# Re-interleaving the feed-forward chunk pipeline across the scalar, vector and tensor engines

A Trainium2 kernel in raw Bass, reviewed for correctness before it was run.

## The reference

~~~python
import numpy as np
import jax
import jax.numpy as jnp
def _softmax(x, axis=-1):
    return jax.nn.softmax(x, axis=axis)
def _gelu(x):
    return jax.nn.gelu(x, approximate=True)
def _silu(x):
    return jax.nn.silu(x)
def _sigmoid(x):
    return jax.nn.sigmoid(x)
def _layernorm(x, axis=-1, eps=1e-05):
    m = jnp.mean(x, axis=axis, keepdims=True)
    v = jnp.var(x, axis=axis, keepdims=True)
    return (x - m) / jnp.sqrt(v + eps)
def _scatter_add(tgt, idx, src, axis=0):
    return tgt.at[idx].add(src)
def _segment_sum(src, seg, n):
    return jax.ops.segment_sum(src, seg, n)
kernel_name = 'mk_seq_postln_d1_jaxref_r8_9871b7'
def setup_inputs(seed: int=0):
    np.random.seed(seed)
    _w = jnp.asarray
    def _L0_attn_setup():
        import jax, jax.numpy as jnp
        import numpy as np
        N_LAYER = 12
        N_HEAD = 16
        N_EMBD = 128
        key = jax.random.key(seed)
        k0, k1, k2 = jax.random.split(key, 3)
        B, T, C = (4, 256, N_EMBD)
        inputs_embeds = jax.random.normal(k0, (B, T, C), dtype=jnp.float32)
        Wqkv = jax.random.normal(k1, (N_LAYER, 3 * C, C), dtype=jnp.float32) * 0.0002
        bqkv = jnp.zeros((N_LAYER, 3 * C), dtype=jnp.float32)
        Wproj = jax.random.normal(k2, (N_LAYER, C, C), dtype=jnp.float32) * 0.0002
        bproj = jnp.zeros((N_LAYER, C), dtype=jnp.float32)
        return {'inputs_embeds': inputs_embeds, 'Wqkv': Wqkv, 'bqkv': bqkv, 'Wproj': Wproj, 'bproj': bproj}
    _L0_attn_in = _L0_attn_setup()
    def _L0_ffn_setup():
        import jax, jax.numpy as jnp
        import numpy as np
        DIM = 128
        HIDDEN = 384
        SCALE = 1.0 / 127.0
        def _dequant(w_int, dtype):
            return w_int.astype(dtype) * jnp.asarray(SCALE, dtype)
        key = jax.random.key(seed)
        k_x, k_g, k_u, k_d = jax.random.split(key, 4)
        x = jax.random.normal(k_x, (4, 256, DIM), dtype=jnp.float32)
        w_gate = jax.random.randint(k_g, (HIDDEN, DIM), -127, 128, dtype=jnp.int32)
        w_up = jax.random.randint(k_u, (HIDDEN, DIM), -127, 128, dtype=jnp.int32)
        w_down = jax.random.randint(k_d, (DIM, HIDDEN), -127, 128, dtype=jnp.int32)
        return {'x': x, 'w_gate': w_gate, 'w_up': w_up, 'w_down': w_down}
    _L0_ffn_in = _L0_ffn_setup()
    _d = {'L0_attn_inputs_embeds': _L0_attn_in['inputs_embeds'], 'L0_attn_Wqkv': _L0_attn_in['Wqkv'], 'L0_attn_bqkv': _L0_attn_in['bqkv'], 'L0_attn_Wproj': _L0_attn_in['Wproj'], 'L0_attn_bproj': _L0_attn_in['bproj'], 'L0_ffn_w_gate': _L0_ffn_in['w_gate'], 'L0_ffn_w_up': _L0_ffn_in['w_up'], 'L0_ffn_w_down': _L0_ffn_in['w_down']}
    _x0 = _d['L0_attn_inputs_embeds']
    _d['L0_attn_inputs_embeds'] = jax.random.normal(jax.random.fold_in(jax.random.key(seed), 1), (16, 256, 128), dtype=_x0.dtype)
    del _x0
    return _d
def reference(L0_attn_inputs_embeds, L0_attn_Wqkv, L0_attn_bqkv, L0_attn_Wproj, L0_attn_bproj, L0_ffn_w_gate, L0_ffn_w_up, L0_ffn_w_down):
    def _L0_attn_ref(inputs_embeds, Wqkv, bqkv, Wproj, bproj):
        import jax, jax.numpy as jnp
        import numpy as np
        N_LAYER = 12
        N_HEAD = 16
        N_EMBD = 128
        B, T, C = inputs_embeds.shape
        H = N_HEAD
        D = C // H
        scale = 1.0 / np.sqrt(D).astype(np.float32)
        x = inputs_embeds
        for i in range(N_LAYER):
            qkv = x @ Wqkv[i].T + bqkv[i]
            q, k, v = jnp.split(qkv, 3, axis=-1)
            q = q.reshape(B, T, H, D).transpose(0, 2, 1, 3)
            k = k.reshape(B, T, H, D).transpose(0, 2, 1, 3)
            v = v.reshape(B, T, H, D).transpose(0, 2, 1, 3)
            att = jnp.einsum('bhqd,bhkd->bhqk', q, k) * scale
            y = jnp.einsum('bhqk,bhkd->bhqd', att, v)
            y = y.transpose(0, 2, 1, 3).reshape(B, T, C)
            x = y @ Wproj[i].T + bproj[i] + x
        return x
    def _L0_ffn_ref(x, w_gate, w_up, w_down):
        import jax, jax.numpy as jnp
        import numpy as np
        DIM = 128
        HIDDEN = 384
        SCALE = 1.0 / 127.0
        def _dequant(w_int, dtype):
            return w_int.astype(dtype) * jnp.asarray(SCALE, dtype)
        wg = _dequant(w_gate, x.dtype)
        wu = _dequant(w_up, x.dtype)
        wd = _dequant(w_down, x.dtype)
        gate = jnp.einsum('bsd,hd->bsh', x, wg)
        up = jnp.einsum('bsd,hd->bsh', x, wu)
        h = jax.nn.silu(gate) * up
        return jnp.einsum('bsh,dh->bsd', h, wd)
    x = L0_attn_inputs_embeds
    x = _layernorm(x + _L0_attn_ref(x, L0_attn_Wqkv, L0_attn_bqkv, L0_attn_Wproj, L0_attn_bproj), axis=-1)
    x = _layernorm(x + _L0_ffn_ref(x, L0_ffn_w_gate, L0_ffn_w_up, L0_ffn_w_down), axis=-1)
    return x
_drawn_inputs = setup_inputs
def setup_inputs(seed=0):
    import zlib
    import numpy as np
    out = dict(_drawn_inputs(seed))
    spreads = {'L0_attn_bqkv': (0.0, 0.8), 'L0_attn_bproj': (0.0, 0.1)}
    factors = {'L0_attn_Wqkv': 8.0, 'L0_attn_Wproj': 8.0}
    for name, (base, spread) in spreads.items():
        noise = np.random.default_rng([zlib.crc32(name.encode()), seed]).standard_normal(out[name].shape)
        drawn = base * np.exp(spread * noise) if base else spread * noise
        out[name] = jnp.asarray(drawn.astype(out[name].dtype))
    for name, factor in factors.items():
        out[name] = (out[name] * factor).astype(out[name].dtype)
    return out
~~~

## The kernel before

This version passed the check below.

Parts that the change does not touch are left out, as marked.

~~~python
from contextlib import ExitStack
import numpy as np
import concourse.bass as bass
from concourse import mybir
F32 = mybir.dt.float32
F32R = mybir.dt.float32r
I32 = mybir.dt.int32
ALU = mybir.AluOpType
ACT = mybir.ActivationFunctionType
AX_X = mybir.AxisListType.X
P = 128
LAYERS = 12
BATCHES = 16
T = 256
HEADS = 16
HEAD = P // HEADS
QUAD = 32
QUADS = P // QUAD
GROUPS = 4
GB = BATCHES // GROUPS
PAIRS = BATCHES // 2
HIDDEN = 384
HC = HIDDEN // P
TILES = BATCHES * T // P
CT = 4
CHUNKS = TILES // CT
EPS = 1e-5
WARM_START = 7
FW_LAYER = 1
LOW_LAYER = 6
WHOLE = 1
SPLIT = BATCHES - WHOLE
STEPS = GROUPS + 1
REST = (GROUPS - 1) * P
SPREAD_LAYER = 3
SCALE_ATT = float(np.float32(1.0) / np.sqrt(np.float32(HEAD)))
SCALE_W = float(np.float32(1.0 / 127.0))
SCALE_HID = SCALE_W * SCALE_W
H1_BUFS = 4
WQ, WK, WV, WP = 0, QUADS * P, (QUADS + 1) * P, (QUADS + 2) * P
BQ = (QUADS + 3) * P
BK, BV, BP = BQ + QUAD, BQ + QUAD + P, BQ + QUAD + 2 * P
WCOLS = BP + 1
C_ID, C_PROJ, C_BLK, C_HOT = 0, P, 2 * P, 2 * P + QUAD
C_ONE = C_HOT + GB
C_OWN = C_ONE + 1
C_LOW = C_OWN + 1
CCOLS = C_LOW + 1
S_H, S_MU, S_B, SCOLS = 0, P, P + 2, 2 * P + 2
def build(nc, x_tok, x_chan, weights, ffn_weights, consts, out):
    x_v = x_tok.rearrange("p (t c) -> p t c", t=TILES)
    out_v = out.rearrange("(n t p) c -> n p t c", p=P, t=CT)
    with ExitStack() as ctx:
        def sb(name, shape, dt=F32):
            return ctx.enter_context(nc.sbuf_tensor(name, shape, dt))
        def sem(name):
            return ctx.enter_context(nc.semaphore(name))
        ps = ctx.enter_context(nc.psum_tensor("ps", [P, 8, 512], F32))
        WARM_BANK = 7
        S_FIRST, S_REST = slice(0, 4), slice(4, 8)
        N_BANKS = slice(0, 4)
        GK_BANKS = (2, 3, 0, 1)
        ROWS_BANK = 4
        M_BANKS = (6, 7, 4, 5)
        H_BANKS = (4, 5, 6, 7)
        SHIFT_BANK = 7
        B_WHOLE_BANK = 6
        PAIR_BANKS = (slice(2, 4), slice(0, 2), slice(4, 6), slice(6, 8))
        A_BANKS = (4, 5, 3, 2)
        NUB_FIRST_BANK, NU_ROWS_BANK, NU_PART_BANK = 6, 2, 5
        NUB_BANKS = (4, 5, 6, 7)
        Z_FIRST_BANKS = (7, 4)
        Z_BANK, HT_BANK, DOWN_BANK = 0, 1, 2
        LAST_DOWN_BANKS = (0, 1)
        GATE_BANKS, UP_BANKS = (4, 6, 3), (5, 7, 4)
# ... lines 76 to 283 left out
        def z_bank(n, t):
            return Z_FIRST_BANKS[t // 2] if n == 0 else Z_BANK
        def by_group(part):
            return part.rearrange("p (g b) k -> p g k b", b=GB)
        def pair_banks(e):
# ... lines 289 to 324 left out
        def _(pool):
# ... lines 326 to 404 left out
            pool.wait_ge(o_ready, 1)
            for h, ready in ((0, rstd1_half_ready), (1, rstd1_ready)):
                pool.wait_ge(var1_ready, halves[h].stop)
                nc.gpsimd.tensor_tensor(rstd1[:, halves[h]], var1[:, halves[h]], minus_half[:, halves[h]], ALU.pow).then_inc(ready, 1)
# ... lines 409 to 419 left out
        def _(act):
# ... lines 421 to 429 left out
            def layer(s, at, last, first):
# ... lines 431 to 433 left out
                act.wait_ge(w_in[s], at(8, 16 - 8 * s))
                if not first:
                    act.wait_ge(n_done, at(1, 0))
                nc.scalar.copy(wq_hi[:, :], w[:, s, WQ:WQ + QUADS * P]).then_inc(wq_hi_ready, 1)
                if at(1, 0) == FW_LAYER:
                    act.wait_ge(fw_in, 16)
                    nc.scalar.copy(fw[:, 0:2 * HIDDEN], fw_int[:, 0:2 * HIDDEN]).then_inc(ffn_chain, 1)
                if at(1, 0) == FW_LAYER + 1:
                    act.wait_ge(ffn_chain, 1)
                    nc.scalar.copy(wgu_hi[:, 0:2 * HIDDEN], fw[:, 0:2 * HIDDEN]).then_inc(ffn_chain, 1)
                if at(1, 0) == FW_LAYER + 2:
                    nc.scalar.copy(fw[:, 2 * HIDDEN:], fw_int[:, 2 * HIDDEN:]).then_inc(ffn_chain, 1)
                    act.wait_ge(ffn_chain, 3)
                    nc.scalar.copy(wgu_hi[:, 2 * HIDDEN:], fw[:, 2 * HIDDEN:]).then_inc(ffn_chain, 1)
                act.wait_ge(s_done, at(2, 1))
                nc.scalar.copy(s_rows[:, 0:2, :], ps[:, S_FIRST, 0:P][:, 0:2, :]).then_inc(s_low_half_ready, 1)
                act.wait_ge(s_done, at(2, 2))
                for i in range(QUADS - 1):
                    nc.scalar.copy(s_hi[:, i, :], ps[:, S_REST.start + i, 0:REST]).then_inc(s_hi_ready, 1)
                if not first:
                    act.wait_ge(b_whole_done, at(WHOLE, 0))
                    nc.scalar.copy(b_whole[:, :, :], ps[:, B_WHOLE_BANK, 0:WHOLE * P].rearrange("p (b c) -> p b c", b=WHOLE))\
                        .then_inc(b_whole_ready, WHOLE)
                if last:
                    return
                def step_high(g):
                    act.wait_ge(step_ready, at(STEPS, g + 2))
# ... lines 461 to 482 left out
            def nub_copy(g):
                if g == 0:
                    act.wait_ge(nub_done, 2)
                    nc.scalar.copy(nu_b[:, 2:GB, :], products(NUB_BANKS[0])[:, 2:GB, :]).then_inc(nub_ready, 1)
                else:
                    nc.scalar.copy(group(nu_b, g), products(NUB_BANKS[g])).then_inc(nub_ready, 1)
            def norm1(n):
                if n:
                    act.wait_ge(rstd1_ready, n + 1)
                if n >= H1_BUFS:
                    act.wait_ge(y_ready, n - H1_BUFS + 2)
                for t in range(CT):
                    if n == 0 and t % 2 == 0:
                        act.wait_ge(rstd1_ready if t else rstd1_half_ready, 1)
                    nc.scalar.activation(h1[:, n % H1_BUFS, t, :], z[:, n % 2, t, :], ACT.Copy, scale=rstd1[:, t:t + 1])\
                        .then_inc(h1_ready, 1)
            def ht_copy(n):
                act.wait_ge(ht_done, n + 1)
                nc.scalar.copy(ht_hi[:, :], ps[:, HT_BANK, :]).then_inc(ht_hi_ready, 1)
            def gate(n, j):
                act.wait_ge(gate_done, n * HC + (j + 1))
                nc.scalar.activation(sg[:, j, :], ps[:, GATE_BANKS[j], :], ACT.Silu, scale=SCALE_W).then_inc(silu_ready, 1)
            def hid_high(n, j):
                act.wait_ge(hid_ready, n * HC + (HC + j + 1))
                if n >= 2:
                    act.wait_ge(down_t_done, n - 1)
                nc.scalar.copy(hid_hi[:, n % 2, j, :], hid[:, j, :]).then_inc(hid_hi_ready, 1)
            def down_copy(n):
                act.wait_ge(down_t_done, n + 1)
                if n:
                    act.wait_ge(down_done, n)
                nc.scalar.copy(down_t, ps[:, DOWN_BANK, :]).then_inc(down_t_ready, 1)
            def chunk(c):
                last = c == CHUNKS - 1
                gate(c, 0)
                gate(c, 1)
                if not last:
                    norm1(c + 1)
                gate(c, 2)
                if not last:
                    ht_copy(c + 1)
                    hid_high(c, 0)
                if c:
                    down_copy(c - 1)
                if not last:
                    hid_high(c, 1)
                    hid_high(c, 2)
            act.wait_ge(nub_done, 1)
            nc.scalar.copy(nu_b[:, 0:2, :], products(NUB_FIRST_BANK)[:, 0:2, :]).then_inc(nub_ready, 1)
            act.wait_ge(nu_part_done, 1)
            for b in range(GB):
                nc.scalar.activation(nu_part_own[:, b, :], ps[:, NU_PART_BANK, 0:P], ACT.Copy, scale=one_hot[:, b:b + 1])\
                    .then_inc(nu_part_own_ready, 1)
            norm1(0)
            ht_copy(0)
            for g in range(GROUPS):
                nub_copy(g)
            for c in range(CHUNKS):
                chunk(c)
            t = CT - 1
            act.wait_ge(rstd2_ready, CHUNKS + 1)
            nc.scalar.activation(o_last[:, t, :], y[:, t, :], ACT.Copy, scale=rstd2[:, t:t + 1]).then_inc(o_last_ready, 1)
            act.wait_ge(o_last_ready, 1)
            act.dma_start(out_v[CHUNKS - 1][:, t, :], o_last[:, t, :]).then_inc(out_done, 16)
        @block.vector
        def _(dve):
            dve.wait_ge(cst_in, 16)
            nc.vector.tensor_copy(state_hi[:, :, S_B:S_B + P], ident.unsqueeze(1).to_broadcast([P, BATCHES, P])).then_inc(b_set, 1)
            nc.vector.tensor_copy(b_whole[:, :, :], ident.unsqueeze(1).to_broadcast([P, WHOLE, P])).then_inc(b_whole_ready, WHOLE)
            nc.vector.memset(var1[:, :], 0.0).then_inc(hid_ready, HC)
            dve.wait_ge(gram_copied, PAIRS)
            dve.wait_ge(zeros_set, 4)
# ... lines 555 to 567 left out
            def layer(s, at, last, first):
                if not first:
                    dve.wait_ge(mu_ready, at(PAIRS, PAIRS))
                    nc.vector.tensor_copy(means_hi[:, :], means[:, :]).then_inc(means_hi_ready, 1)
# ... lines 572 to 591 left out
                if at(1, 0) == LOW_LAYER:
                    dve.wait_ge(ffn_w_ready, 2)
                    nc.vector.tensor_reduce(low_most[:, :], wgu_lo[:].bitcast(F32), AX_X, ALU.max,
                                            apply_absolute_value=True).then_inc(low_most_ready, 1)
                if at(1, 0) == LOW_LAYER + 2:
# ... lines 597 to 608 left out
                if last:
                    nc.vector.tensor_tensor(twice(nu_means), means_by_group[:, :, 0:1, :].to_broadcast([P, GROUPS, 2, GB]),
                                            means_by_group[:, :, 1:2, :].to_broadcast([P, GROUPS, 2, GB]),
                                            ALU.subtract).then_inc(nu_means_ready, 1)
                if not last:
                    nc.vector.tensor_copy(by_group(state_hi[:, :, S_MU:S_B]), means_by_group).then_inc(mu_hi_set, 1)
                    dve.wait_ge(mu_hi_set, at(1, 1))
# ... lines 616 to 628 left out
                def low_of_s(i):
                    if i < QUADS - 1:
                        dve.wait_ge(s_hi_ready, at(QUADS - 1, i + 1))
                    else:
                        dve.wait_ge(s_hi_last_ready, at(1, 1))
                    nc.vector.tensor_tensor(s_lo[:, i, :], ps[:, S_REST.start + i, 0:REST], s_hi[:, i, :].bitcast(F32),
                                            ALU.subtract).then_inc(s_lo_ready, 1)
                def add_identity(g, batches=range(GB)):
                    own = slice(batches[0], batches[-1] + 1)
                    dve.wait_ge(n_done, at(1, 1))
                    if g == GROUPS - 1 and not first:
                        dve.wait_ge(b_whole_done, at(WHOLE, 0))
                    nc.vector.tensor_tensor(group(step, g)[:, own, :], ps[:, N_BANKS, P * g:P * (g + 1)][:, own, :],
                                            (project if last else ident).unsqueeze(1).to_broadcast([P, len(batches), P]),
                                            ALU.add).then_inc(step_ready, 1)
                for g in range(GROUPS):
# ... lines 645 to 658 left out
                if last:
# ... lines 660 to 664 left out
                    add_identity(3)
                    return
                add_identity(1)
                take_shift()
# ... lines 669 to 688 left out
            def z_part(c, n, slot):
                dve.wait_ge(z_done, n + 1)
                nc.vector.tensor_tensor(
                    z[:, slot].rearrange("p (b t) c -> p b t c", b=2),
                    ps[:, Z_BANK, :].rearrange("p (b t c) -> p b t c", b=2, t=2),
                    nu_b[:, bass.ds(c * 2, 2), :].unsqueeze(2).to_broadcast([P, 2, 2, P]), ALU.add).then_inc(z_ready, 1)
            def var_part(n, tile, ready, y_first, square, var, var_ready):
                dve.wait_ge(ready, n + y_first)
                for t in range(CT):
                    nc.vector.tensor_tensor_reduce(out=square[:, t, :], in0=tile[:, t, :], in1=tile[:, t, :], scale=1.0 / P,
                                                   scalar=EPS, op0=ALU.mult, op1=ALU.add,
                                                   accum_out=var[:, t:t + 1]).then_inc(var_ready, 1)
            def var1_part(n, slot):
                var_part(n, z[:, slot], z_ready, 1, sq, var1, var1_ready)
            def ht_part(n):
                dve.wait_ge(ht_hi_ready, n + 1)
                nc.vector.tensor_tensor(ht_lo[:, :], ps[:, HT_BANK, :], ht_hi[:, :].bitcast(F32),
                                        ALU.subtract).then_inc(ht_lo_ready, 1)
            def hid_part(n, j):
                dve.wait_ge(silu_ready, n * HC + (j + 1))
                dve.wait_ge(up_done, n * HC + (j + 1))
                if n and j < HC - 1:
                    dve.wait_ge(hid_lo_first_ready, (HC - 1) * (n - 1) + j + 1)
                nc.vector.scalar_tensor_tensor(hid[:, j, :], ps[:, UP_BANKS[j], :], SCALE_HID, sg[:, j, :],
                                               ALU.mult, ALU.mult).then_inc(hid_ready, 1)
            def hid_low_last(n):
                j = HC - 1
                dve.wait_ge(hid_hi_ready, n * HC + (j + 1))
                nc.vector.tensor_tensor(hid_lo[:, n % 2, j, :], hid[:, j, :], hid_hi[:, n % 2, j, :].bitcast(F32),
                                        ALU.subtract).then_inc(hid_lo_last_ready, 1)
            def y_part(n):
                dve.wait_ge(down_done, n + 1)
                dve.wait_ge(o_ready, n + 1)
                nc.vector.tensor_tensor(y[:, :, :], ps[:, DOWN_BANK, :].rearrange("p (t c) -> p t c", t=CT), h1[:, n % H1_BUFS],
                                        ALU.add).then_inc(y_ready, 1)
            def var2_part(n):
                var_part(n, y, y_ready, 2, sq2, var2, var2_ready)
            def chunk(c):
                if 1 <= c < CHUNKS - 1:
                    dve.wait_ge(rstd1_ready, c + 1)
                    var1_part(c + 1, (c + 1) % 2)
                if c >= 2:
                    y_part(c - 2)
                hid_part(c, 0)
                hid_part(c, 1)
                if c >= 2:
                    var2_part(c - 2)
                hid_part(c, 2)
                if c < CHUNKS - 1:
                    ht_part(c + 1)
                    hid_low_last(c)
                if c < CHUNKS - 2:
                    z_part(c + 2, c + 2, c % 2)
            dve.wait_ge(nub_ready, 1)
            for b, done, ready in ((0, z_half_done, z_half_ready), (1, z_done, z_ready)):
                two = range(2 * b, 2 * b + 2)
                dve.wait_ge(done, 1)
                nc.vector.tensor_tensor(
                    z[:, 0, 2 * b:2 * b + 2, :], ps[:, Z_FIRST_BANKS[b], 2 * P * b:2 * P * (b + 1)].rearrange("p (t c) -> p t c", t=2),
                    nu_b[:, b:b + 1, :].to_broadcast([P, 2, P]), ALU.add).then_inc(ready, 1)
                dve.wait_ge(ready, 1)
                for t in two:
                    nc.vector.tensor_tensor_reduce(out=sq[:, t, :], in0=z[:, 0, t, :], in1=z[:, 0, t, :], scale=1.0 / P,
                                                   scalar=EPS, op0=ALU.mult, op1=ALU.add,
                                                   accum_out=var1[:, t:t + 1]).then_inc(var1_ready, 1)
            dve.wait_ge(nu_rows_done, 1)
            dve.wait_ge(nu_part_own_ready, GB)
            for b in range(GB):
                nc.vector.scalar_tensor_tensor(nu_own[:, b, :], one_product(NU_ROWS_BANK, b), one_hot[:, b:b + 1],
                                               nu_part_own[:, b, :], ALU.mult, ALU.add).then_inc(nu_own_ready, 1)
            a_part(1)
            dve.wait_ge(nu_hi_ready, 1)
            nc.vector.scalar_tensor_tensor(nu_split[:, :, :], nu_hi[:].bitcast(F32), low_rows, nu_own[:, :, :],
                                           ALU.mult, ALU.add).then_inc(nu_split_ready, 1)
            a_part(2)
            ht_part(0)
            dve.wait_ge(nub_ready, 2)
            z_part(1, 1, 1)
            dve.wait_ge(rstd1_ready, 1)
            var1_part(1, 1)
            a_part(3)
            dve.wait_ge(nub_ready, 1 + GROUPS)
# ... lines 771 to 773 left out
            y_part(CHUNKS - 2)
            var2_part(CHUNKS - 2)
            last_slot, parts = (CHUNKS - 1) % H1_BUFS, [range(CT)[part] for part in halves]
            for h in range(2):
                dve.wait_ge(down_done, CHUNKS + h)
# ... lines 779 to 781 left out
                dve.wait_ge(y_ready, CHUNKS + 1 + h)
                for t in parts[h]:
                    nc.vector.tensor_tensor_reduce(out=sq2[:, t, :], in0=y[:, t, :], in1=y[:, t, :], scale=1.0 / P,
                                                   scalar=EPS, op0=ALU.mult, op1=ALU.add,
                                                   accum_out=var2[:, t:t + 1]).then_inc(var2_ready, 1)
            for h in range(2):
                dve.wait_ge(rstd2_ready, CHUNKS + h)
                part = scaled[h]
                nc.vector.tensor_tensor(
                    o_last[:, part, :], y[:, part, :],
                    rstd2[:, part].unsqueeze(2).to_broadcast([P, part.stop - part.start, P]), ALU.mult).then_inc(o_ready, 1)
        @block.tensor
        def _(pe):
            def three_pass(dst, l_hi, l_lo, r_hi, r_lo):
                nc.tensor.matmul(dst, l_hi, r_hi, start=True, stop=False)
                nc.tensor.matmul(dst, l_hi, r_lo, start=False, stop=False)
                return nc.tensor.matmul(dst, l_lo, r_hi, start=False, stop=True)
            def keep_warm(count):
                for _ in range(count):
                    nc.tensor.matmul(ps[:, WARM_BANK, 0:P], zeros, zeros, start=True, stop=True)
            keep_warm(WARM_START)
            for pair in range(PAIRS):
                pe.wait_ge(x_in[pair], 16 if pair else 32)
                for k in range(2):
                    for part in range(2):
                        t = 2 * (2 * pair + k) + part
                        last = nc.tensor.matmul(ps[:, pair, k * (P + 1):(k + 1) * (P + 1)], xt[:, t, 0:P], xt[:, t, :],
                                                start=part == 0, stop=part == 1)
                last.then_inc(gram_done, 1)
            def shift_stage(s, n):
# ... lines 812 to 818 left out
            def layer(s, at, last_layer, first):
                def gk_stage(g, pairs=(0, 1)):
# ... lines 821 to 826 left out
                    for b in range(GB * g + 2 * pairs[0], GB * g + 2 * pairs[-1] + 2):
                        last = nc.tensor.matmul(one_product(GK_BANKS[g], b), gram_raw[:, b, 0:P] if first else gram[:, b, :],
                                                w[:, s, WK:WK + P], start=True, stop=True)
                    if 1 in pairs:
                        last.then_inc(gk_done, 1)
                def m_means():
                    for i in range(GROUPS):
                        for q in range(QUADS):
                            own, r = slice(QUAD * i, QUAD * (i + 1)), slice(QUAD * q, QUAD * (q + 1))
                            nc.tensor.matmul(ps[r, M_BANKS[i], 0:P], rows[own, P + QUAD * q:P + QUAD * (q + 1)],
                                             kdiag[own, :, r], start=True, stop=False)
                def m_tokens(g):
                    pe.wait_ge(gk_ready, at(GROUPS, g + 1))
                    for q in range(QUADS):
                        r = slice(QUAD * q, QUAD * (q + 1))
                        last = nc.tensor.matmul(ps[r, M_BANKS[g], 0:P], w[:, s, WV + QUAD * q:WV + QUAD * (q + 1)],
                                                gk[:, GB * g:GB * (g + 1), r], start=False, stop=True)
                    last.then_inc(m_done, 1)
                def rows_stage():
                    rows_out = ps[:, ROWS_BANK, 0:2 * P]
                    if first:
                        pe.wait_ge(mu_ready, PAIRS)
                        nc.tensor.matmul(rows_out, means[:, :], w[:, s, WK:WK + 2 * P], start=True, stop=True).then_inc(mean_done, 1)
                        return
                    pe.wait_ge(means_hi_ready, at(1, 0))
                    pe.wait_ge(wkv_lo_ready, at(1, 0))
                    nc.tensor.matmul(rows_out, means_hi[:, :], wkv_hi[:, :], start=True, stop=False)
                    nc.tensor.matmul(rows_out, means_hi[:, :], wkv_lo[:, :], start=False, stop=False)
                    pe.wait_ge(means_lo_ready, at(1, 0))
                    nc.tensor.matmul(rows_out, means_lo[:, :], wkv_hi[:, :], start=False, stop=True).then_inc(mean_done, 1)
                def s_stage(groups, banks, takes):
                    pe.wait_ge(m_ready, at(GROUPS, takes))
# ... lines 859 to 882 left out
                def n_rest():
                    def one_pass(left, right, i, first_pass=False, last_pass=False):
                        for k in range(QUADS):
                            r = slice(QUAD * k, QUAD * (k + 1))
# ... lines 887 to 898 left out
                    for i in range(QUADS):
                        pe.wait_ge(s_lo_ready, at(QUADS, i + 1))
                        done = one_pass(wq_hi, s_lo, i, last_pass=i == QUADS - 1)
                    done.then_inc(n_done, 1)
                pe.wait_ge(w_in[s], at(8, 16 - 8 * s))
                gk_stage(0)
# ... lines 905 to 907 left out
                gk_stage(1, pairs=(1,))
                if not first:
                    rows_stage()
                gk_stage(2)
# ... lines 912 to 922 left out
                n_rest()
                if not first:
                    b_whole_stage()
                shift_stage(s, at(1, 1))
                if last_layer:
                    return
                for g in range(GROUPS):
                    if H_BANKS[g] == B_WHOLE_BANK and not first:
                        pe.wait_ge(b_whole_ready, at(WHOLE, WHOLE))
                    if H_BANKS[g] == SHIFT_BANK:
                        pe.wait_ge(shift_ready, at(1, 1))
                    for b in range(GB * g, GB * (g + 1)):
                        if g == 0 and b % 2 == 0:
                            pe.wait_ge(step_ready, at(STEPS, b // 2 + 1))
                        elif b % GB == 0:
                            pe.wait_ge(step_ready, at(STEPS, g + 2))
                        last = nc.tensor.matmul(one_product(H_BANKS[g], b), gram_raw[:, b, 0:P] if first else gram[:, b, :],
                                                step[:, b, :], start=True, stop=True)
                    last.then_inc(h_done, 1)
# ... lines 942 to 963 left out
            def a_stage(g):
                pe.wait_ge(bsum_ready, g + 1)
                for b in range(GB * g, GB * (g + 1)):
                    if g == 0 and b % 2 == 0:
                        pe.wait_ge(step_ready, STEPS * (LAYERS - 1) + b // 2 + 1)
                    left = b_whole[:, b - SPLIT, :] if b >= SPLIT else bsum[:, b, :]
                    last = nc.tensor.matmul(one_product(A_BANKS[g], b), left, step[:, b, :], start=True, stop=True)
                last.then_inc(a_done, 1)
            def nub_first():
                for b in range(2):
                    nc.tensor.matmul(one_product(NUB_FIRST_BANK, b), mu_column(b).to_broadcast([P, P]), step[:, b, :],
                                     start=b == 0, stop=False)
                pe.wait_ge(nu_part_ready, 1)
                for b in range(2):
                    last = nc.tensor.matmul(one_product(NUB_FIRST_BANK, b), nu_column(b).to_broadcast([P, P]), project,
                                            start=False, stop=b == 1)
                last.then_inc(nub_done, 1)
            def nu_part_rows():
                nc.tensor.matmul(ps[:, NU_PART_BANK, 0:P], nu_part[:, :], project, start=True, stop=True).then_inc(nu_part_done, 1)
            def nu_rows():
                for g in range(GROUPS):
                    r = slice(QUAD * g, QUAD * (g + 1))
                    last = nc.tensor.matmul(ps[r, NU_ROWS_BANK, :].rearrange("p (b c) -> p b c", b=GB), nu_means[:, r],
                                            group(step, g), start=True, stop=True)
                last.then_inc(nu_rows_done, 1)
            def nub_stage():
                pe.wait_ge(own_spread_ready, 1)
                pe.wait_ge(nu_split_ready, 1)
                for g in range(GROUPS):
                    r = slice(QUAD * g, QUAD * (g + 1))
                    last = nc.tensor.matmul(products(NUB_BANKS[g]), own_spread[r, :], nu_split[r, :, :], start=True, stop=True)
                last.then_inc(nub_done, 1)
            def z_stage(n, tokens=range(CT)):
                pe.wait_ge(xchan_in[n], 16)
                for t in tokens:
                    last = nc.tensor.matmul(
                        ps[:, z_bank(n, t), P * t:P * (t + 1)], xchan[:, CT * P * n + P * t:CT * P * n + P * (t + 1)],
                        a_cent[:, 2 * n + t // 2, :], start=True, stop=True)
                    if n == 0 and t == 1:
                        last.then_inc(z_half_done, 1)
                if CT - 1 in tokens:
                    last.then_inc(z_done, 1)
            def ht_stage(n):
                for t in range(CT):
                    pe.wait_ge(h1_ready, n * CT + (t + 1))
                    last = nc.tensor.transpose(ps[:, HT_BANK, P * t:P * (t + 1)], h1[:, n % H1_BUFS, t, :], ident)
                last.then_inc(ht_done, 1)
            def gate_stage(n, j, low, spread):
                for part, bank, done in ((0, GATE_BANKS[j], gate_done), (1, UP_BANKS[j], up_done)):
                    if spread and bank in NUB_BANKS[1:]:
                        pe.wait_ge(nub_ready, 2 + NUB_BANKS.index(bank))
                    if part == 1 and j == HC - 1:
                        pe.wait_ge(silu_ready, n * HC + 1)
                    elif part == 0 and j == 0:
                        pe.wait_ge(hid_ready, n * HC + HC)
                    col = slice(HIDDEN * part + P * j, HIDDEN * part + P * (j + 1))
                    if low:
                        three_pass(ps[:, bank, :], wgu_hi[:, col], wgu_lo[:, col], ht_hi[:, :], ht_lo[:, :])\
                            .then_inc(done, 1)
                    else:
                        nc.tensor.matmul(ps[:, bank, :], wgu_hi[:, col], ht_hi[:, :], start=True, stop=False)
                        nc.tensor.matmul(ps[:, bank, :], wgu_hi[:, col], ht_lo[:, :], start=False, stop=True)\
                            .then_inc(done, 1)
            def down_t_stage(n, low):
                out = ps[:, DOWN_BANK, :]
                pe.wait_ge(y_ready, n + 1)
                def of(part, j):
                    return part[:, 2 * HIDDEN + P * j:2 * HIDDEN + P * (j + 1)]
                for j in range(HC):
                    pe.wait_ge(hid_hi_ready, n * HC + (j + 1))
                    nc.tensor.matmul(out, of(wgu_hi, j), hid_hi[:, n % 2, j, :], start=j == 0, stop=False)
                    if low:
                        nc.tensor.matmul(out, of(wgu_lo, j), hid_hi[:, n % 2, j, :], start=False, stop=False)
                for j in range(HC):
                    if j < HC - 1:
                        pe.wait_ge(hid_lo_first_ready, (HC - 1) * n + j + 1)
                    else:
                        pe.wait_ge(hid_lo_last_ready, n + 1)
                    last = nc.tensor.matmul(out, of(wgu_hi, j), hid_lo[:, n % 2, j, :], start=False, stop=j == HC - 1)
                last.then_inc(down_t_done, 1)
            def down_back_stage(n):
                pe.wait_ge(down_t_ready, n + 1)
                for t in range(CT):
                    last = nc.tensor.matmul(ps[:, DOWN_BANK, P * t:P * (t + 1)], down_t[:, P * t:P * (t + 1)], project,
                                            start=True, stop=True)
                last.then_inc(down_done, 1)
            def last_down_stage():
                n = CHUNKS - 1
                def products_of(j, tokens, first=(), final=()):
                    pe.wait_ge(hid_ready, n * HC + (HC + j + 1))
                    for t in tokens:
                        last = nc.tensor.matmul(ps[:, LAST_DOWN_BANKS[t // 2], P * t:P * (t + 1)], hid[:, j, P * t:P * (t + 1)],
                                                wd[:, j, :], start=t in first, stop=t in final)
                    return last
                products_of(0, (0, 1, 2), first=(0, 2))
                products_of(1, (0, 1))
                products_of(2, (0, 1), final=(1,)).then_inc(down_done, 1)
                products_of(0, (3,))
                products_of(1, (2, 3))
                products_of(2, (2, 3), final=(3,)).then_inc(down_done, 1)
            a_stage(0)
            pe.wait_ge(b_whole_ready, WHOLE * LAYERS)
            pe.wait_ge(nu_means_ready, 1)
            nub_first()
            nu_part_rows()
            pe.wait_ge(a_ready, 1)
            z_stage(0)
            pe.wait_ge(step_ready, STEPS * LAYERS)
            nu_rows()
            pe.wait_ge(nu_part_own_ready, GB)
            a_stage(1)
            a_stage(2)
            z_stage(1, range(CT // 2))
            ht_stage(0)
            z_stage(1, range(CT // 2, CT))
            pe.wait_ge(a_ready, 2)
            nub_stage()
            pe.wait_ge(a_ready, 3)
            a_stage(3)
            pe.wait_ge(nub_ready, 2)
            def chunk(c, low):
                pe.wait_ge(ht_lo_ready, c + 1)
                for j in range(HC):
                    gate_stage(c, j, low, spread=not low and c == 0)
                if c == 0:
                    pe.wait_ge(z_ready, 2)
                    z_stage(2)
                    ht_stage(1)
                    return
                if c + 1 < CHUNKS:
                    ht_stage(c + 1)
                down_t_stage(c - 1, low)
                if c + 2 < CHUNKS:
                    pe.wait_ge(z_ready, c + 2)
                    z_stage(c + 2)
                down_back_stage(c - 1)
                if c == CHUNKS - 1:
                    last_down_stage()
            def chunks(low):
                if low:
                    pe.wait_ge(nub_ready, 1 + GROUPS)
                    pe.wait_ge(a_ready, GROUPS)
                for c in range(CHUNKS):
                    chunk(c, low)
            with nc.If(low_part[0] == 0):
                chunks(False)
            with nc.Else():
                chunks(True)
def lay_out(x, wqkv, bqkv, wproj, bproj, w_gate, w_up, w_down):
    f = np.float32
    wts = np.empty((LAYERS, P, WCOLS), f)
    for r in range(QUADS):
        wts[:, :, WQ + P * r:WQ + P * (r + 1)] = np.tile(wqkv[:, QUAD * r:QUAD * (r + 1)], (1, QUADS, 1))
    wts[:, :, WK:WK + P] = wqkv[:, P:2 * P].transpose(0, 2, 1)
    wts[:, :, WV:WV + P] = wqkv[:, 2 * P:3 * P].transpose(0, 2, 1)
    wts[:, :, WP:WP + P] = wproj.transpose(0, 2, 1)
    wts[:, :, BQ:BQ + QUAD] = 0
    for h in range(HEADS):
        rows, col = slice(HEAD * h, HEAD * (h + 1)), BQ + HEAD * (h % (QUAD // HEAD))
        wts[:, rows, col:col + HEAD] = bqkv[:, None, rows]
    wts[:, :, BK:BP] = 0
    for g in range(GROUPS):
        wts[:, QUAD * g:QUAD * g + GB, BK:BP] = bqkv[:, None, P:]
    wts[:, :, BP] = bproj
    ffn = np.concatenate([w_gate.T, w_up.T, w_down.T.reshape(HC, P, P).transpose(1, 0, 2).reshape(P, HIDDEN)], axis=1)
    cst = np.zeros((P, CCOLS), f)
    cst[:, C_ID:C_ID + P] = np.eye(P)
# ... lines 1131 to 1144 left out
    x_tok[:, :, 0:P] = flat.reshape(TILES, P, P).transpose(1, 0, 2)
    return {
        "x_tok": x_tok.reshape(P, TILES * (P + 1)),
        "x_chan": np.ascontiguousarray(flat.T),
# ... lines 1149 to 1152 left out
def kernel(L0_attn_inputs_embeds, L0_attn_Wqkv, L0_attn_bqkv, L0_attn_Wproj, L0_attn_bproj,
# ... lines 1154 to 1156 left out
    arrays = lay_out(*(np.asarray(a) for a in (
        L0_attn_inputs_embeds, L0_attn_Wqkv, L0_attn_bqkv, L0_attn_Wproj, L0_attn_bproj,
        L0_ffn_w_gate, L0_ffn_w_up, L0_ffn_w_down)))
    nc = bacc.Bacc("TRN2", target_bir_lowering=False, num_devices=1)
    args = [nc.dram_tensor(n, a.shape, mybir.dt.from_np(a.dtype), kind="ExternalInput").ap() for n, a in arrays.items()]
    args.append(nc.dram_tensor("out", (BATCHES * T, P), F32, kind="ExternalOutput").ap())
    build(nc, *args)
    r = run_bass_kernel_spmd(nc, [arrays], core_ids=[0])
    return r.results[0]["out"].reshape(BATCHES, T, P)
~~~

## The change

The change reorders the steady-state loop over the eight feed-forward chunks so that the tensor engine has fewer gaps. The down projection of chunk c-1 is split into a high and a low pass and threaded between the gate/up products of chunk c. The z product of chunk c+2 moves to the head of the chunk, and the transpose for chunk c+1 sits between the last gate and the last up product. The scalar and vector queues are reordered to match, with the first variance taken one chunk earlier and the second directly after its residual sum.

~~~diff
--- before.py
+++ after.py
@@ -514,18 +514,21 @@
                 nc.scalar.copy(down_t, ps[:, DOWN_BANK, :]).then_inc(down_t_ready, 1)
             def chunk(c):
                 last = c == CHUNKS - 1
                 gate(c, 0)
-                gate(c, 1)
+                if c == 0:
+                    gate(c, 1)
                 if not last:
                     norm1(c + 1)
+                if c:
+                    gate(c, 1)
+                if not last:
+                    hid_high(c, 0)
+                if c:
+                    down_copy(c - 1)
                 gate(c, 2)
                 if not last:
                     ht_copy(c + 1)
-                    hid_high(c, 0)
-                if c:
-                    down_copy(c - 1)
-                if not last:
                     hid_high(c, 1)
                     hid_high(c, 2)
             act.wait_ge(nub_done, 1)
             nc.scalar.copy(nu_b[:, 0:2, :], products(NUB_FIRST_BANK)[:, 0:2, :]).then_inc(nub_ready, 1)
@@ -723,23 +726,23 @@
                                         ALU.add).then_inc(y_ready, 1)
             def var2_part(n):
                 var_part(n, y, y_ready, 2, sq2, var2, var2_ready)
             def chunk(c):
-                if 1 <= c < CHUNKS - 1:
-                    dve.wait_ge(rstd1_ready, c + 1)
-                    var1_part(c + 1, (c + 1) % 2)
+                if c:
+                    ht_part(c)
                 if c >= 2:
                     y_part(c - 2)
+                    var2_part(c - 2)
+                if c:
+                    hid_low_last(c - 1)
                 hid_part(c, 0)
-                hid_part(c, 1)
-                if c >= 2:
-                    var2_part(c - 2)
-                hid_part(c, 2)
-                if c < CHUNKS - 1:
-                    ht_part(c + 1)
-                    hid_low_last(c)
                 if c < CHUNKS - 2:
                     z_part(c + 2, c + 2, c % 2)
+                hid_part(c, 1)
+                if c < CHUNKS - 2:
+                    dve.wait_ge(rstd1_ready, c + 2)
+                    var1_part(c + 2, c % 2)
+                hid_part(c, 2)
             dve.wait_ge(nub_ready, 1)
             for b, done, ready in ((0, z_half_done, z_half_ready), (1, z_done, z_ready)):
                 two = range(2 * b, 2 * b + 2)
                 dve.wait_ge(done, 1)
@@ -1007,10 +1010,11 @@
                 for t in range(CT):
                     pe.wait_ge(h1_ready, n * CT + (t + 1))
                     last = nc.tensor.transpose(ps[:, HT_BANK, P * t:P * (t + 1)], h1[:, n % H1_BUFS, t, :], ident)
                 last.then_inc(ht_done, 1)
-            def gate_stage(n, j, low, spread):
-                for part, bank, done in ((0, GATE_BANKS[j], gate_done), (1, UP_BANKS[j], up_done)):
+            def gate_stage(n, j, low, spread, parts=(0, 1)):
+                for part in parts:
+                    bank, done = ((GATE_BANKS[j], gate_done), (UP_BANKS[j], up_done))[part]
                     if spread and bank in NUB_BANKS[1:]:
                         pe.wait_ge(nub_ready, 2 + NUB_BANKS.index(bank))
                     if part == 1 and j == HC - 1:
                         pe.wait_ge(silu_ready, n * HC + 1)
@@ -1023,24 +1027,26 @@
                     else:
                         nc.tensor.matmul(ps[:, bank, :], wgu_hi[:, col], ht_hi[:, :], start=True, stop=False)
                         nc.tensor.matmul(ps[:, bank, :], wgu_hi[:, col], ht_lo[:, :], start=False, stop=True)\
                             .then_inc(done, 1)
-            def down_t_stage(n, low):
+            def of_down(part, j):
+                return part[:, 2 * HIDDEN + P * j:2 * HIDDEN + P * (j + 1)]
+            def down_t_high(n, low):
                 out = ps[:, DOWN_BANK, :]
                 pe.wait_ge(y_ready, n + 1)
-                def of(part, j):
-                    return part[:, 2 * HIDDEN + P * j:2 * HIDDEN + P * (j + 1)]
                 for j in range(HC):
                     pe.wait_ge(hid_hi_ready, n * HC + (j + 1))
-                    nc.tensor.matmul(out, of(wgu_hi, j), hid_hi[:, n % 2, j, :], start=j == 0, stop=False)
+                    nc.tensor.matmul(out, of_down(wgu_hi, j), hid_hi[:, n % 2, j, :], start=j == 0, stop=False)
                     if low:
-                        nc.tensor.matmul(out, of(wgu_lo, j), hid_hi[:, n % 2, j, :], start=False, stop=False)
+                        nc.tensor.matmul(out, of_down(wgu_lo, j), hid_hi[:, n % 2, j, :], start=False, stop=False)
+            def down_t_low(n):
                 for j in range(HC):
                     if j < HC - 1:
                         pe.wait_ge(hid_lo_first_ready, (HC - 1) * n + j + 1)
                     else:
                         pe.wait_ge(hid_lo_last_ready, n + 1)
-                    last = nc.tensor.matmul(out, of(wgu_hi, j), hid_lo[:, n % 2, j, :], start=False, stop=j == HC - 1)
+                    last = nc.tensor.matmul(ps[:, DOWN_BANK, :], of_down(wgu_hi, j), hid_lo[:, n % 2, j, :],
+                                            start=False, stop=j == HC - 1)
                 last.then_inc(down_t_done, 1)
             def down_back_stage(n):
                 pe.wait_ge(down_t_ready, n + 1)
                 for t in range(CT):
@@ -1081,23 +1087,30 @@
             pe.wait_ge(a_ready, 3)
             a_stage(3)
             pe.wait_ge(nub_ready, 2)
             def chunk(c, low):
-                pe.wait_ge(ht_lo_ready, c + 1)
-                for j in range(HC):
-                    gate_stage(c, j, low, spread=not low and c == 0)
-                if c == 0:
-                    pe.wait_ge(z_ready, 2)
-                    z_stage(2)
-                    ht_stage(1)
-                    return
-                if c + 1 < CHUNKS:
-                    ht_stage(c + 1)
-                down_t_stage(c - 1, low)
-                if c + 2 < CHUNKS:
+                spread = not low and c == 0
+                if 1 <= c < CHUNKS - 2:
                     pe.wait_ge(z_ready, c + 2)
                     z_stage(c + 2)
-                down_back_stage(c - 1)
+                pe.wait_ge(ht_lo_ready, c + 1)
+                gate_stage(c, 0, low, spread)
+                if c:
+                    down_t_high(c - 1, low)
+                gate_stage(c, 1, low, spread)
+                if c:
+                    down_t_low(c - 1)
+                else:
+                    pe.wait_ge(z_ready, c + 2)
+                    z_stage(c + 2)
+                gate_stage(c, 2, low, spread, parts=(0,))
+                if 1 <= c < CHUNKS - 1:
+                    ht_stage(c + 1)
+                gate_stage(c, 2, low, spread, parts=(1,))
+                if c:
+                    down_back_stage(c - 1)
+                else:
+                    ht_stage(c + 1)
                 if c == CHUNKS - 1:
                     last_down_stage()
             def chunks(low):
                 if low:
~~~

## The check

The check is the build for the chip, then a run in the instruction-level simulator with its race detector on. The run must end, and the outputs must be finite and agree with the reference within bounds. The ways it can end:

A. it passes
B. a data race: two accesses to the same memory (SBUF, PSUM or DRAM) that nothing orders, a PSUM bank conflict among them
C. a semaphore race: a wait that different increments can meet, or an increment or clear that is not ordered with a wait and can change what the wait sees
D. deadlock or hang: instructions wait on each other for ever, whether the build finds the cycle, the simulator stops, or the run times out
E. NaN or inf turns up in an output or on the way
F. wrong values: finite, but they differ from the reference by more than the check allows
G. a read of memory that was never written or still holds another tile's data, or an access out of bounds
H. the build refuses the kernel: no space, an operand or instruction that the hardware rules do not allow, or a check of the builder such as low-precision accumulation
I. the chip stops the program with an error

## The review, before the run

CHUNKS is 8 and HC is 3. `hid_ready` starts at 3, and `y_ready` evidently starts at 1.

**`ht_hi`, the place that deserves the least trust.** It is one buffer, always used as `ht_hi[:, :]`. ACT writes it in `ht_copy(n)`, whose only wait is `act.wait_ge(ht_done, n + 1)`. PE reads it in every `gate_stage`. Before the change, `ht_stage(c + 1)` followed all of chunk c's gate and up products. `ht_done` therefore also meant that PE had finished with the old `ht_hi`.

For 1 <= c < 7, PE now runs `gate_stage(c, 2, ..., parts=(0,))`, then `ht_stage(c + 1)`, then `gate_stage(c, 2, ..., parts=(1,))`. That last stage still reads `ht_hi[:, :]` of chunk c.

Take c = 1:
- `ht_stage(2)` brings `ht_done` to 3, which is exactly what `ht_copy(2)` waits for.
- ACT's preceding `gate(1, 2)` waits `gate_done >= 6`, which comes from the gate product, not the up product.
- PE's own wait before the up product, `silu_ready >= 4`, was met by `gate(1, 0)` and orders nothing later on ACT.
- `up_done` reaches ACT only through `hid_part(1, 2)` and `hid_high(1, 2)`, both after `ht_copy(2)`.

ACT's overwrite and PE's read are therefore unordered. ACT may often be late, because it first finishes a 512-column Silu, but no semaphore guarantees that. If they overlap, the third up slab mixes two chunks. Chunk 0 keeps its transpose last and is safe.

**`ht_lo`.** It is safe. `ht_part(c+1)` follows `hid_part(c, 2)` on DVE, which waits `up_done >= 3c+3`.

**HT_BANK.** It is safe. PE waits `ht_lo_ready >= c+1`, so DVE and ACT have read it before `ht_stage(c+1)`.

**Z_BANK and `z`.** `z_stage(c+2)` waits `z_ready >= c+2`, meaning `z_part(c+1)` is done. `z_part(c+2)` overwrites the slot read by `norm1(c)`. It follows `hid_part(c, 0)`, whose `silu_ready` wait covers that earlier ACT work.

**`var1`.** `var1_part(c+2)` waits `rstd1_ready >= c+2`, so Pool has consumed the previous variance.

**`rstd1`.** For c >= 1, `gate(c, 1)` follows `norm1(c+1)`, so `hid_part(c, 1)` implies the old `rstd1` was read. For c = 0 the order is reversed. Safety there needs Pool's omitted code to wait on `h1_ready` or on later ACT work, which makes it a second suspicion of the same kind.

**DOWN_BANK.** `down_t_high(c-1)` waits `y_ready >= c`, so `y_part(c-2)` has read the bank. `down_back_stage` waits `down_t_ready`. The accumulation stays open across gate products, which use other banks (3 to 7), so its written-bits survive.

**Gate and up banks.** Bank 4 is shared by gate 0 and up 2, and is guarded by `silu_ready >= 3c+1`. Reuse across chunks is guarded by `hid_ready >= 3c+3`.

**`hid`, `hid_hi`, `hid_lo`, `h1`.** The waits on `hid_lo_first_ready`, `down_t_done` and `y_ready` still cover each reuse but that of `hid[:, 2, :]`. For that one, `hid_part(c, 2)` on DVE waits `up_done >= 3c+3`, and on PE that up product follows `down_t_low(c-1)`, which waits for `hid_low_last(c-1)` through `hid_lo_last_ready`.

**Deadlock.** PE's `down_t_high(c-1)` needs `hid_high(c-1, 2)` and `y_part(c-2)`, which depend only on PE work from chunk c-1. ACT's `down_copy(c-1)` needs `down_t_low(c-1)`, which precedes gate 2 on PE. `hid_high(c, 0)` needs `hid_part(c, 0)`, which among chunk c's gate and up products needs only gate/up 0. Pool sees `var1` and `var2` earlier than before. No cycle appears.

**Tail.** Chunk 7 issues neither a z nor a transpose stage. `down_done` reaches 7 before `last_down_stage`, and banks 0 and 1 are drained by then.

**Shapes, space, numerics.** Operands and tiles are unchanged. The high-then-low accumulation order is the same as before.

Chances: A 7%, B 85%, C 2%, D 3%, E 0.5%, F 1.5%, G 0.4%, H 0.4%, I 0.2%.

Forecast: B

## The result

The version failed with a data race.

~~~text
RaceCondition: Single-core race (core 0)
WRITE(ht_hi) without proper synchronization with prior op READ(ht_hi) which is PE instruction #2400, but this WRITE is only synchronized with PE instructions through #2399.
Prior Instruction I-5663 :  PE Matmult wait:S[silu_ready]>=4 out=[dt.float32@ps_set+2048:[[4096, 128], [1, 512]]] in=[dt.float32r@ht_hi_set:[[512, 128], [1, 512]], dt.float32r@wgu_hi_set+640:[[1152, 128], [1, 128]]] start_tensor_calc=True stop_tensor_calc=False tile_size=(128, 128) tile_position=(0, 0) 
Current Instruction I-1183 : ACT TensorCopy wait:S[ht_done]>=3 out=[dt.float32r@ht_hi_set:[[512, 128], [1, 512]]] in=[dt.float32@ps_set+512:[[4096, 128], [1, 512]]]  update:S[ht_hi_ready]++1
~~~

## The repair

A later version passed the same check. Against the failing version:

~~~diff
--- before.py
+++ after.py
@@ -492,18 +492,20 @@
                 if n >= H1_BUFS:
                     act.wait_ge(y_ready, n - H1_BUFS + 2)
                 for t in range(CT):
                     if n == 0 and t % 2 == 0:
                         act.wait_ge(rstd1_ready if t else rstd1_half_ready, 1)
                     nc.scalar.activation(h1[:, n % H1_BUFS, t, :], z[:, n % 2, t, :], ACT.Copy, scale=rstd1[:, t:t + 1])\
                         .then_inc(h1_ready, 1)
             def ht_copy(n):
                 act.wait_ge(ht_done, n + 1)
+                if n:
+                    act.wait_ge(up_done, n * HC)
                 nc.scalar.copy(ht_hi[:, :], ps[:, HT_BANK, :]).then_inc(ht_hi_ready, 1)
             def gate(n, j):
                 act.wait_ge(gate_done, n * HC + (j + 1))
                 nc.scalar.activation(sg[:, j, :], ps[:, GATE_BANKS[j], :], ACT.Silu, scale=SCALE_W).then_inc(silu_ready, 1)
             def hid_high(n, j):
                 act.wait_ge(hid_ready, n * HC + (HC + j + 1))
                 if n >= 2:
                     act.wait_ge(down_t_done, n - 1)
                 nc.scalar.copy(hid_hi[:, n % 2, j, :], hid[:, j, :]).then_inc(hid_hi_ready, 1)
~~~

## Why

The fault lies between the tensor queue and the scalar queue, over the single buffer `ht_hi`. PE reads it in every gate and up product. ACT overwrites it in `ht_copy(n)`, whose only wait in the failing version is `act.wait_ge(ht_done, n + 1)`.

Before the change, PE ran `gate_stage` for all three `j` and only then `ht_stage(c + 1)`. PE finishes its matmuls in program order. The `ht_done` increment from the last transpose therefore also told ACT that every reader of the old `ht_hi` was finished. That second meaning was not written in any line.

The change splits the last stage. For 1 <= c < 7, PE now runs `gate_stage(c, 2, low, spread, parts=(0,))`, then `ht_stage(c + 1)`, then `gate_stage(c, 2, low, spread, parts=(1,))`. The up product comes after the transposes and still reads `ht_hi[:, :]` of chunk c, so `ht_done` no longer covers it.

The message fits this in each number:
- The write waits `S[ht_done]>=3`. With `n + 1 = 3` it is `ht_copy(2)`. Its input at `ps_set+512` is bank 1, `HT_BANK`.
- The read waits `S[silu_ready]>=4`. With `n * HC + 1 = 4`, n is 1.
- Its output at `ps_set+2048` is bank 2048 / 512 = 4, which is `UP_BANKS[2]`.
- Its weights at `wgu_hi_set+640` start at column 384 + 256, so they are part 1, `j` = 2.

The read is thus the first matmul of chunk 1's third up product. The write is synchronised through #2399, one short of #2400. By code order #2399 should be the last transpose of `ht_stage(2)`, which carries the `ht_done` increment.

No other path closes the gap. Ahead of `ht_copy(2)` on ACT, `gate(1, 2)` waits `gate_done >= 6`, which comes from the gate product before the transposes. Of chunk 1's up products, `hid_high(1, 0)` depends on product 0 alone, and `down_copy(0)` depends on PE work from before the transposes. Chunk 0 does not race, because its `ht_stage(c + 1)` stays after both parts of gate 2.

The repair adds `act.wait_ge(up_done, n * HC)` to `ht_copy` for n > 0. For n = 2 the value is 6: three up products of chunk 0 and three of chunk 1. `up_done` is incremented by the final matmul of each product, so the wait covers all reads of `ht_hi`, in the three-pass branch too.

This is a cure: it orders the write after the last reader. It adds no cycle. Beyond what `ht_done` already required of PE, the third up product waits for `silu_ready >= 3c + 1`, which `gate(c, 0)` supplies earlier on ACT. `if n:` only skips the wait where no earlier chunk exists, since 0 would be met at once. At n = 1 the wait adds no ordering, for the reason given for chunk 0.

Every other line of the reordering stands unchanged in the version that passed, so none of it had to change for this check. The printed matmul does not by itself show which branch of `low_part` ran, since both begin the product with the same matmul. Nothing shows whether the two accesses overlapped in time, or what the added wait costs.

## On a chip

It could do harm on a chip: the Trainium skill's architecture overview says that the engines run in parallel and synchronise only through semaphores, and the code has none between this read and this write. If ACT's copy lands while PE still streams `ht_hi`, part of the third up product is computed from the next chunk's activations, giving wrong values with no wait to stop it. Whether the timing on a chip would bring the two together is not shown.

## The review in hindsight

The review named the buffer, the trip and the two accesses that the tool reported. The deciding step was to ask what `ht_done` used to imply: "`ht_done` therefore also meant that PE had finished with the old `ht_hi`." It then worked c = 1 with numbers and checked the nearest alternative paths to ACT.

One sentence is loose: "`up_done` reaches ACT only through `hid_part(1, 2)` and `hid_high(1, 2)`, both after `ht_copy(2)`." `hid_part` runs on DVE and has no place in ACT's queue. Of the two, only `hid_high(1, 2)` stands after `ht_copy(2)` there. `up_done` also reaches ACT through `hid_high(1, 0)`, but only for up product 0. The conclusion is unaffected.

The second suspicion, `rstd1` at c = 0, was left open because Pool's lines there are omitted. The repair does not touch it and the repaired version passed, so the check raised nothing there.

## What to carry to other kernels

When a producer stage is moved ahead of some of the work that used to precede it on the same engine, list what its completion semaphore implied by position. Each implied guarantee that the move breaks, that another engine relies on and that no other chain of waits supplies needs a wait of its own. For every buffer with one copy, find its last reader on each engine after the move and check that the next writer is ordered after each of them, by a wait on an increment that covers that reader, by a chain of waits or by an explicit drain, not only after the arrival of its own input. Check the high and the low half of a split value separately: here `ht_part(c + 1)` came after the last up product by way of DVE, while for 1 <= c < 7 `ht_copy(c + 1)` on ACT was not ordered after it.
